# A change to a kernel

A Trainium2 kernel in raw Bass. Each change is traced through the code before it is run; then its result is given, and at the end why.

## The inputs

From the reference program:

~~~python
kernel_name = 'mk_flamingo_gated_d1_seqx_r8_f89d4c'
~~~

The reference program's inputs, by name, type and shape:

~~~text
x: float32 [8, 256, 128]
ctx_768: float32 [8, 64, 96]
mask_BxS2_bk0: bool [8, 64]
g_xattn: float32 [1]
g_ffn: float32 [1]
L0_xattn_W_q: float32 [128, 512]
L0_xattn_W_k: float32 [96, 512]
L0_xattn_W_v: float32 [96, 512]
L0_xattn_W_o: float32 [512, 128]
L0_xattn_b_o: float32 [128]
L0_ffn_Ws1: float32 [128, 512]
L0_ffn_bs1: float32 [512]
L0_ffn_Ws2: float32 [256, 128]
L0_ffn_bs2: float32 [128]
L0_ffn_We1: float32 [12, 128, 768]
L0_ffn_be1: float32 [12, 768]
L0_ffn_We2: float32 [12, 384, 128]
L0_ffn_be2: float32 [12, 128]
L0_ffn_Wr: float32 [128, 12]
L0_ffn_br: float32 [12]
~~~

## The kernel

This version passes the check below. Parts that the changes do not touch are left out, as marked.

~~~python
from contextlib import ExitStack
import concourse.bass as bass
from concourse import mybir
F32 = mybir.dt.float32
BF16 = mybir.dt.bfloat16
F32R = mybir.dt.float32r
I32 = mybir.dt.int32
U32 = mybir.dt.uint32
U8 = mybir.dt.uint8
ALU = mybir.AluOpType
ACT = mybir.ActivationFunctionType
AX = mybir.AxisListType
P = 128
HEADS = 8
DH = 64
TAU = 1.5
EPS = 1e-5
MASKED = -float(2 ** 120)
FOLD_BANK = (6, 7, 2, 3, 5, 7, 5, 7)
NOWHERE = 1 << 20
def flamingo_block(nc, x, ctx, mask, g_xattn, g_ffn, Wq, Wk, Wv, Wo, bo,
                   Ws1, bs1, Ws2, bs2, We1, be1, We2, be2, Wr, br, out):
    B, T, D = x.shape
    KEYS, C = ctx.shape[1:]
    E, _, HE = We1.shape
    HS = Ws1.shape[1]
    HR, HSH = HE // 2, HS // 2
    RC = HR // P
    SC = HSH // P
    TOKENS = B * T
    J = T // P
    NT = B * J
    CAP = TOKENS + P
    ROW = D + 2
    TILES = (2 * TOKENS + E * (P - 1)) // P
    assert D == P and T % P == 0 and HEADS * DH == Wq.shape[1] and HEADS * KEYS == 512
    assert J == 2 and SC == 2 and TILES % 4 == 3 and B % 2 == 0
    slots = nc.dram_tensor("slots", [E * CAP + P, ROW], F32).ap()
    bias_dram = nc.dram_tensor("bias_dram", [E, 3, HE + D], BF16).ap()
    chosen = nc.dram_tensor("chosen", [2 * TOKENS, D], F32).ap()
    with ExitStack() as stack:
        def sb(name, shape, dt=F32):
            return stack.enter_context(nc.sbuf_tensor(name, shape, dt))
        def sem(name):
            return stack.enter_context(nc.semaphore(name))
        bank = [stack.enter_context(nc.psum_tensor(f"bank{i}", [P, 512], F32)) for i in range(8)]
# ... lines 47 to 71 left out
        b2_3 = sb("b2_3", [3, E, D], BF16)
        b_parts = sb("b_parts", [E, 3, HE + D], BF16)
        ident = sb("ident", [P, P])
        before = sb("before", [P, P], BF16)
        ones_b = sb("ones_b", [P, P], BF16)
        one_row = sb("one_row", [1, P], BF16)
        three_rows = sb("three_rows", [3, P], BF16)
# ... lines 79 to 154 left out
        row_i = sb("row_i", [1, TILES], I32)
        tok = sb("tok", [P, 4, ROW])
        tokT = sb("tokT", [P, 2, 2, P], F32R)
        hidT = sb("hidT", [P, 2, HR])
        b1_raw = hidT[0:E, :, :].rearrange("p a n -> p (a n)")
        work = sb("work", [P, 2 * (HE + D)])
        b_rest = work[0:E, :].rearrange("p (a n) -> p a n", a=2)
        gel = work[:, 0:1024].rearrange("p (a n) -> p a n", a=2)
        hid = work[:, 1024:1024 + 2 * HR].rearrange("p (a n) -> p a n", a=2)
        hid_s = (ex, prT[:, :, :, :].rearrange("p j c n -> p j (c n)"))
        ind = shifted[0:1, :, :].rearrange("p j n -> p (j n)")[:, 0:TILES * E].rearrange("p (t e) -> p t e", e=E)
        indc = pr[0:1, :, :].rearrange("p j n -> p (j n)")[:, 0:TILES * E].rearrange("p (t e) -> p t e", e=E)
        meta = sb("meta", [P, 4, 2])
        yt = sb("yt", [P, 4, D])
        ych = m_sb[:, :, :, :].rearrange("p b h (q k) -> p b (h q k)", q=1).rearrange(
            "p b (j k d) -> p b j k d", j=J, k=2)
# ... lines 171 to 179 left out
        cnt_pe cnt_done chain chain_dve apart_dve apart_pool pad_ready table_done pads_stored
        we_hi we_lo_pool we_lo_dve tokT_hi up_pe gel_done hidS_done yS_pe yS_done
        tokT_pe tokT_done meta_done hid_done hidT_pe hidT_done y_pe yt_done
        fin_a fin_done stored""".split()
        S = {n: sem(n) for n in names}
# ... lines 185 to 188 left out
        def steps(eng, body):
            for s in range(4):
                body(s, s % 2)
            with eng.Fori(2, B // 2) as pair:
                body(pair * 2, 0)
                body(pair * 2 + 1, 1)
            body(B, 0)
            body(B + 1, 1)
        def on(s, lag, count=B):
            return not isinstance(s, int) or 0 <= s - lag < count
        def tile_steps(eng, body):
            for i in range(6):
                body(i, i % 4)
            with eng.Fori(1, (TILES - 3) // 4) as turn:
                for n in range(4):
                    body(turn * 4 + (2 + n), (2 + n) % 4)
            for i in range(TILES - 1, TILES + 2):
                body(i, i % 4)
        def since(eng, s, first, semaphore, count):
            if not isinstance(s, int) or s >= first:
                eng.wait_ge(semaphore, count)
        def apart(eng, *waits):
            for semaphore, count in waits:
                eng.wait_ge(semaphore, count)
            eng.sem_inc(S["apart_dve" if eng is nc.vector else "apart_pool"], 1)
        def pick(t, b):
            if isinstance(b, int):
                return t[:, b]
            v = t[:, bass.ds(b, 1)]
            dims = ["c", "d", "e"][:len(v.shape) - 2]
            return v.rearrange(f"p a {' '.join(dims)} -> p (a {dims[0]}) {' '.join(dims[1:])}")
        block = stack.enter_context(nc.Block())
        @block.sync
        def _(sp):
            xv = x.rearrange("b (p j) d -> p b j d", j=J)
            sp.dma_start(wq_sb[:, :, :], Wq.rearrange("d (c n) -> d c n", c=4)).then_inc(S["ld_wq"], 16)
            sp.dma_start(wk_sb[:, :, :], Wk.rearrange("d (c n) -> d c n", c=4)).then_inc(S["ld_wk"], 16)
            sp.dma_start(ctx_sb[:, :, :], ctx.rearrange("b k c -> (b k) c").rearrange("(t p) c -> p t c", p=P)
                         ).then_inc(S["ld_ctx"], 16)
            sp.dma_start(x_sb[:, 0:B, :, :], xv).then_inc(S["ld_x"], 16)
            sp.dma_start(mask_sb[:, :, :], mask.unsqueeze(0)).then_inc(S["ld_mask"], 16)
            sp.dma_start(wv_sb[:, :, :], Wv.rearrange("d (c n) -> d c n", c=4)).then_inc(S["ld_wv"], 16)
            sp.dma_start(wo_sb[:, :, :], Wo.rearrange("(c p) n -> p c n", p=P)).then_inc(S["ld_wo"], 16)
            for dst, src in ((gates[:, 0:1], g_xattn), (gates[:, 1:2], g_ffn), (bo_sb[:, :], bo), (bs2_sb[:, :], bs2),
                             (br_sb[:, :], br)):
                sp.dma_start(dst, src.partition_broadcast(P)).then_inc(S["ld_small"], 16)
            sp.dma_start(wr_sb[:, :], Wr).then_inc(S["ld_wr"], 16)
            sp.dma_start(b1_raw, be1).then_inc(S["ld_be"], 16)
            sp.dma_start(b2_raw[:, :], be2).then_inc(S["ld_be"], 16)
            with nc.allow_non_contiguous_dma(reason="512 biases, one per partition"):
                sp.dma_start(bs1_sb[:, :], bs1.rearrange("(c p) -> p c", p=P)).then_inc(S["ld_ws"], 16)
            sp.dma_start(ws1_sb[:, :], Ws1).then_inc(S["ld_ws"], 16)
            sp.dma_start(ws2_sb[:, :, :], Ws2.rearrange("(c p) n -> p c n", p=P)).then_inc(S["ld_ws"], 16)
            sp.dma_start(we1_sb[:, :, :], We1.rearrange("e d n -> d e n")).then_inc(S["ld_we"], 16)
            sp.dma_start(we2_sb[:, :, :, :], We2.rearrange("e (c p) n -> p e c n", p=P)).then_inc(S["ld_we"], 16)
            sp.wait_ge(S["bias_parts"], 3)
            sp.dma_start(bias_dram, b_parts[:, :, :]).then_inc(S["bias_out"], 16)
            sp.wait_ge(S["bias_out"], 16)
            by_part = bias_dram.rearrange("e t n -> t e n")
            sp.dma_start(b1_3[0:3, :, :], by_part[:, :, 0:HE]).then_inc(S["ld_b3"], 16)
            sp.dma_start(b2_3[0:3, :, :], by_part[:, :, HE:HE + D]).then_inc(S["ld_b3"], 16)
            sp.wait_ge(S["pad_ready"], 1)
            sp.wait_ge(S["consts"], 1)
# ... lines 252 to 260 left out
            def load(k, u):
                since(sp, k, 4, S["tokT_pe"], k - 3)
                since(sp, k, 4, S["meta_done"], k - 3)
                r = nc.values_load(row_i[0:1, bass.ds(k, 1)], engines=(mybir.EngineType.SP,), min_val=0,
                                   max_val=E * CAP, skip_runtime_bounds_check_because="cut at E * CAP")
                sp.dma_start(tok[:, u, :], slots[bass.ds(r, P), :]).then_inc(tile_in[u], 16)
            for k in range(4):
                load(k, k)
# ... lines 269 to 287 left out
        def _(pool):
            g = nc.gpsimd
            g.memset(ident[:, :], 0.0)
            g.memset(before[:, :], 1.0)
            g.memset(pad_row[:, :], 0.0)
            g.memset(one_row[:, :], 1.0)
            g.memset(three_rows[:, :], 1.0)
            g.memset(ones_b[:, :], 1.0)
            g.memset(eps_c[:, :], EPS)
            g.memset(x_sb[:, B:B + 2, :, :], 0.0)
            g.memset(seen[:, 0, :], 0.0)
            g.memset(tri_e[:, :, :], 1.0)
            g.iota(iota_e[:, :], [[1, E]], base=0, channel_multiplier=0, allow_small_or_imprecise_dtypes=True)
            g.iota(base_e[:, :], [[CAP, E]], base=0, channel_multiplier=0, allow_small_or_imprecise_dtypes=True)
            g.iota(tile_no[:, :], [[1, TILES]], base=0, channel_multiplier=0, allow_small_or_imprecise_dtypes=True)
            g.iota(dest_i[:, :, :, :], [[2 * T, B], [2, J], [1, 2]], base=0, channel_multiplier=2 * J
                   ).then_inc(S["chain"], 1)
            pool.wait_ge(S["chain"], 1)
            g.affine_select(out=ident[:, :], in_=ident[:, :], compare_op=ALU.not_equal, fill=1.0, base=0,
                            pattern=[[-1, P]], channel_multiplier=1)
            g.affine_select(out=before[:, :], in_=before[:, :], compare_op=ALU.is_gt, fill=0.0, base=0,
# ... lines 309 to 323 left out
            def step(s, par):
# ... lines 325 to 332 left out
                if on(s, 1):
# ... lines 334 to 340 left out
                    g.tensor_copy(payload[:, q, :, :, D + 1:D + 2].rearrange("p j k o -> p j (k o)").bitcast(I32),
                                  pick(dest_i, b)).then_inc(S["pay_meta"], 1)
                if on(s, 2):
                    b = s - 2
# ... lines 345 to 357 left out
            def tile(i, u):
                if on(i, 0, TILES):
                    free = [] if isinstance(i, int) and i < 4 else [(tile_out[u], (i - u) * 4)]
                    apart(pool, (tile_in[u], (i - u) * 4 + 16), *free)
                    g.tensor_copy(meta[:, u, :].bitcast(I32), tok[:, u, D:D + 2].bitcast(I32)
                                  ).then_inc(S["meta_done"], 1)
                if on(i, 2, TILES):
                    v = (u - 2) % 4
                    apart(pool, (S["yt_done"], i - 1), (S["meta_done"], i - 1))
                    g.indirect_dma_start(
                        out=chosen[:, :],
                        out_offset=bass.IndirectOffsetOnAxis(ap=meta[:, v, 1:2].bitcast(U32), axis=0),
                        in_=yt[:, v, :], in_offset=None, bounds_check=2 * TOKENS - 1, oob_is_err=False
                    ).then_inc(tile_out[v], 16)
            tile_steps(pool, tile)
        @block.scalar
        def _(act):
# ... lines 375 to 392 left out
            act.wait_ge(S["ln1_done"], 1)
            a.activation(y1[:, :, :], ln1[:, :, :], ACT.Exp, scale=-0.5).then_inc(S["y1_done"], 1)
            def keep_scores_fold(h):
                act.wait_ge(S["fold_pe"], h + 1)
                a.activation(m_sb[:, :, h, :], bank[(0, 1, 6, 7)[h % 4]][:, :].rearrange("p (b k) -> p b k", b=B),
                             ACT.Copy).then_inc(S["fold_evac"], 1)
            def keep_heads_fold(q):
                act.wait_ge(S["setup_pe"], 7 + q)
                a.activation(bvo_sb[:, q, :, :], bank[2 + q][0:C, :].rearrange("p (c n) -> p c n", c=4), ACT.Copy
                             ).then_inc(S["setup_act"], 1)
            def keep_values_fold(n):
                act.wait_ge(S["fold_pe"], HEADS + n + 1)
                for half in range(2):
                    ins = a.activation(vw_sb[64:128, n // 2 * 2 + half, :, :],
                                       bank[FOLD_BANK[n]][64 * half:64 * half + 64, :].rearrange(
                                           "p (c n) -> p c n", c=4), ACT.Copy)
                ins.then_inc(S["fold_evac"], 1)
            def high_halves(experts):
                for e in experts:
                    if e == 0:
                        act.wait_ge(S["ld_we"], 32)
                        act.wait_ge(S["xb_done"], B)
                    if (e + 1) * HE > sizes[0]:
                        act.wait_ge(S["scores_pe"], NT)
                    if (e + 1) * HE > sizes[0] + sizes[1]:
                        act.wait_ge(S["pv_pe"], NT)
                    a.activation(we1_hi[:, e, :], we1_sb[:, e, :], ACT.Copy).then_inc(S["we_hi"], 1)
            def normalise(b, par):
                since(act, b, 2, S["xnT_pe"], b - 1)
                for j in range(J):
                    a.activation(xn[:, par, j, :], pick(x_sb, b)[:, j, :], ACT.Identity,
                                 bias=pick(nb1, b)[:, j:j + 1], scale=pick(rs1, b)[:, j:j + 1]
                                 ).then_inc(S["xn_done"], 1)
            def keep_xnT(b, par):
                act.wait_ge(S["xnT_pe"], b + 1)
                since(act, b, 2, S["scores_pe"], (b - 1) * J)
                a.activation(xnT[:, par, :], bank[4][:, 0:J * P], ACT.Copy).then_inc(S["xnT_done"], 1)
            def exponent(s, j):
                act.wait_ge(S["shifted_done"], s * J + (j + 1))
                since(act, s, 1, S["norm_done"], s * J + (j - 1))
                a.activation(ex[:, j, :], shifted[:, j, :], ACT.Exp, scale=DH ** -0.5).then_inc(S["exp_done"], 1)
            def keep_prT(s, j):
                act.wait_ge(S["prT_pe"], s * J + (j + 1))
                since(act, s, 1, S["pv_pe"], s * J + (j - 1))
                a.activation(prT[:, j, :, :], bank[2 + j][:, :].rearrange("p (c n) -> p c n", c=4), ACT.Copy
                             ).then_inc(S["prT_done"], 1)
            keep_scores_fold(1)
# ... lines 440 to 446 left out
            def step(s, par):
                if on(s, 2):
                    act.wait_ge(S["x2T_pe"], s - 1)
                    a.activation(x2T_now[:, par, :], bank[5][:, 0:J * P], ACT.Copy).then_inc(S["x2T_done"], 1)
                if isinstance(s, int) and s == 0:
                    keep_xnT(1, 1)
                    keep_heads_fold(0)
                    keep_heads_fold(1)
                    exponent(0, 0)
                    exponent(0, 1)
                elif isinstance(s, int) and s == 1:
                    keep_values_fold(5)
                    exponent(1, 0)
# ... lines 460 to 466 left out
                if on(s, 2):
                    a.activation(pick(x2T, s - 2), bank[5][:, 0:J * P], ACT.Copy).then_inc(S["x2T_kept"], 1)
                    if isinstance(s, int) and s >= B:
                        high_halves((0, 1, 2) if s == B else (5, 6))
                    act.wait_ge(S["gd_done"], s - 1)
                    a.activation(ge[:, :], gd[:, :], ACT.Exp, scale=1.0 / TAU).then_inc(S["ge_done"], 1)
                    if isinstance(s, int) and s >= B:
                        high_halves((3, 4) if s == B else (7, 8, 9, 10, 11))
                if isinstance(s, int) and s == 0:
                    keep_values_fold(1)
                    keep_values_fold(3)
                if on(s, 0):
                    normalise(s + 2, par)
                    keep_prT(s, 0)
                if on(s, 1):
                    q = 1 - par
                    act.wait_ge(S["mv2_done"], s * J)
                    a.activation(ln2[:, :], mv2[:, :, 1], ACT.Ln, bias=eps_c[:, 0:1]).then_inc(S["ln2_done"], 1)
                    act.wait_ge(S["ln2_done"], s)
                    a.activation(y2[:, :], ln2[:, :], ACT.Exp, scale=-0.5).then_inc(S["y2_done"], 1)
                if on(s, 0):
                    keep_prT(s, 1)
                if on(s, 1):
                    act.wait_ge(S["rs2_done"], s)
                    since(act, s, 3, scat[q], (s - (1 + q)) * (16 * J))
                    for j in range(J):
                        a.activation(payload[:, q, j, :, 0:D], x1[:, q, j, :].unsqueeze(1).to_broadcast([P, 2, D]),
                                     ACT.Identity, bias=nb2[:, j:j + 1], scale=ln2r[:, j:j + 1]
                                     ).then_inc(S["pay_x"], 1)
            steps(act, step)
            for c in range(4):
                for m in range(SC):
                    n = SC * c + m
                    act.wait_ge(S["up_pe"], n + 1)
                    if n >= 2:
                        act.wait_ge(S["hidS_done"], n - 1)
                    a.activation(gel[:, m, :], bank[m][:, :], ACT.Gelu, bias=bs1_sb[:, SC + m:SC + m + 1]
                                 ).then_inc(S["gel_done"], 1)
            U0 = 4 * SC
            def keep_tokT(k, par):
                act.wait_ge(S["tokT_pe"], k + 1)
                act.wait_ge(S["up_pe"], k + (U0 - 1))
                a.activation(tokT[:, par, 0, :], bank[7][:, 0:P], ACT.Copy).then_inc(S["tokT_hi"], 1)
            def tile(i, u):
                par = u % 2
                if on(i, -1, TILES):
                    keep_tokT(i + 1, 1 - par)
                if on(i, 0, TILES):
                    act.wait_ge(S["up_pe"], i + (U0 + 1))
                    if isinstance(i, int) and i < 2:
                        act.wait_ge(S["hidS_done"], U0)
                    else:
                        act.wait_ge(S["hid_done"], i - 1)
                    a.activation(gel[:, par, 0:HR], bank[par][:, 0:HR], ACT.Gelu).then_inc(S["gel_done"], 1)
                if on(i, 2, TILES):
                    v = (u - 2) % 4
                    act.wait_ge(S["y_pe"], i - 1)
                    act.wait_ge(S["meta_done"], i - 1)
                    since(act, i, 6, tile_out[v], (i - (2 + v)) * 4)
                    a.activation(yt[:, v, :], bank[4][:, 0:D], ACT.Copy, scale=meta[:, v, 0:1]
                                 ).then_inc(S["yt_done"], 1)
            keep_tokT(0, 0)
            tile_steps(act, tile)
        @block.vector
        def _(dve):
            v = nc.vector
            dve.wait_ge(S["setup_pe"], 1)
            v.tensor_copy(wqT, bank[0][:, :].rearrange("p (c n) -> p c n", c=4)).then_inc(S["setup_dve"], 1)
            dve.wait_ge(S["setup_pe"], 3)
            v.tensor_copy(ctxT, bank[2][0:C, :]).then_inc(S["setup_dve"], 1)
            v.memset(mv1[:, B:B + 2, :, :], 0.0).then_inc(S["mv1_done"], 1)
            dve.wait_ge(S["ld_x"], 16)
            for t in range(NT):
                v.bn_stats(st1[:, t, :], x_sb[:, t // J, t % J, :]).then_inc(S["st1_done"], 1)
            dve.wait_ge(S["st1_done"], NT)
            for t in range(NT):
                v.bn_aggr(mv1[:, t // J, t % J, :], st1[:, t, :]).then_inc(S["mv1_done"], 1)
            def keep_scores_fold(h):
                dve.wait_ge(S["fold_pe"], h + 1)
                v.tensor_copy(m_sb[:, :, h, :], bank[(0, 1, 6, 7)[h % 4]][:, :].rearrange("p (b k) -> p b k", b=B)
                              ).then_inc(S["fold_evac_dve"], 1)
            dve.wait_ge(S["ld_mask"], 16)
            v.tensor_scalar(mask_add[:, :, :], mask_sb[:, :, :], 0.0, MASKED, ALU.is_equal, ALU.mult
                            ).then_inc(S["mask_done"], 1)
            keep_scores_fold(0)
            dve.wait_ge(S["y1_done"], 1)
            v.tensor_tensor(q1[:, 0, :, :], y1[:, :, :], y1[:, :, :], ALU.mult).then_inc(S["newton1"], 1)
            dve.wait_ge(S["newton1"], 1)
            v.scalar_tensor_tensor(out=q1[:, 1, :, :], in0=mv1[:, :, :, 1], scalar=EPS, in1=q1[:, 0, :, :],
                                   op0=ALU.add, op1=ALU.mult).then_inc(S["newton1"], 1)
# ... lines 557 to 565 left out
            def keep_values_fold(n):
                dve.wait_ge(S["fold_pe"], HEADS + n + 1)
                for half in range(2):
                    ins = v.tensor_copy(vw_sb[0:64, n // 2 * 2 + half, :, :],
                                        bank[FOLD_BANK[n]][64 * half:64 * half + 64, :].rearrange(
                                            "p (c n) -> p c n", c=4))
                ins.then_inc(S["fold_evac_dve"], 1)
            def split_biases():
                dve.wait_ge(S["ld_be"], 32)
                for dst, lo in ((b1_raw, 0), (b2_raw[:, :], HE)):
                    w = HE if lo == 0 else D
                    v.tensor_copy(b_parts[:, 0, lo:lo + w], dst).then_inc(S["bias_rest"], 1)
                dve.wait_ge(S["bias_rest"], 2)
                for dst, lo in ((b1_raw, 0), (b2_raw[:, :], HE)):
                    w = HE if lo == 0 else D
                    v.tensor_tensor(b_rest[:, 0, lo:lo + w], dst, b_parts[:, 0, lo:lo + w], ALU.subtract
                                    ).then_inc(S["bias_rest"], 1)
                dve.wait_ge(S["bias_rest"], 4)
                v.tensor_copy(b_parts[:, 1, :], b_rest[:, 0, :]).then_inc(S["bias_parts"], 1)
                dve.wait_ge(S["bias_parts"], 1)
                v.tensor_tensor(b_rest[:, 1, :], b_rest[:, 0, :], b_parts[:, 1, :], ALU.subtract).then_inc(S["bias_parts"], 1)
                dve.wait_ge(S["bias_parts"], 2)
                v.tensor_copy(b_parts[:, 2, :], b_rest[:, 1, :]).then_inc(S["bias_parts"], 1)
            def step(s, par):
                now, one, two = on(s, 0), on(s, 1), on(s, 2)
                if isinstance(s, int) and s == B:
                    split_biases()
                n = s - 1
                q = 1 - par
                if now:
# ... lines 596 to 599 left out
                    for j in range(J):
                        dve.wait_ge(S["smax_done"], s * J + (j + 1))
                        since(dve, s, 1, S["exp_done"], s * J + (j - 1))
                        v.tensor_tensor(shifted[:, j, :].rearrange("p (h k) -> p h k", h=HEADS), sc[j],
                                        smax[:, par, j, :].unsqueeze(2).to_broadcast([P, HEADS, KEYS]), ALU.subtract
                                        ).then_inc(S["shifted_done"], 1)
                if isinstance(s, int) and s == 1:
                    keep_values_fold(4)
                def sum_exp(j):
                    dve.wait_ge(S["exp_done"], s * J + (j + 1))
                    v.tensor_reduce(ssum[:, par, j, :], ex[:, j, :].rearrange("p (h k) -> p h k", h=HEADS),
                                    AX.X, ALU.add).then_inc(S["ssum_done"], 1)
                def invert_sum(j):
                    dve.wait_ge(S["ssum_done"], s * J + (j + 1))
                    v.reciprocal(srec[:, par, j, :], ssum[:, par, j, :]).then_inc(S["srec_done"], 1)
# ... lines 615 to 626 left out
                if two:
                    apart(dve, (S["top_done"], n * J))
                    for j in range(J):
                        v.max_index(topi[:, j, :], top[:, j, :], lg[:, j, :]).then_inc(S["topi_done"], 1)
                    v.tensor_tensor(gd[:, :], top[:, :, 1], top[:, :, 0], ALU.subtract).then_inc(S["gd_done"], 1)
                if now:
                    sum_exp(1)
# ... lines 634 to 677 left out
                if two:
# ... lines 679 to 688 left out
                    dve.wait_ge(S["gz2_done"], n)
                    since(dve, s, 4, scat[par], (s - (2 + par)) * (16 * J))
                    v.tensor_scalar(payload[:, par, :, 0, D:D + 1].rearrange("p j o -> p (j o)"), gr[:, :], tg[:, 1:2],
                                    None, ALU.mult).then_inc(S["gr_done"], 1)
# ... lines 693 to 708 left out
                if one:
                    dve.wait_ge(S["q2b"], s)
                    v.tensor_scalar(rs2[:, 1, :], rs2[:, 0, :], -0.5, 1.5, ALU.mult, ALU.add).then_inc(S["q2c"], 1)
                    dve.wait_ge(S["q2c"], s)
                    since(dve, s, 2, S["pay_x"], (s - 1) * J)
                    v.tensor_tensor(ln2r[:, :], y2[:, :], rs2[:, 1, :], ALU.mult).then_inc(S["q2d"], 1)
                    dve.wait_ge(S["q2d"], s)
# ... lines 716 to 719 left out
            def link(ins):
                links[0] += 1
                ins.then_inc(S["chain_dve"], 1)
                dve.wait_ge(S["chain_dve"], links[0] - 1)
# ... lines 724 to 739 left out
            link(v.tensor_reduce(row_s[:, :], indc[:, :, :], AX.X, ALU.add))
            link(v.scalar_tensor_tensor(out=row_f[:, :], in0=tile_no[:, :], scalar=float(P), in1=row_s[:, :],
                                        op0=ALU.mult, op1=ALU.add))
            v.tensor_scalar(row_i[:, :], row_f[:, :], float(E * CAP), None, ALU.min).then_inc(S["table_done"], 1)
            def low_halves(e):
                dve.wait_ge(S["we_hi"], e + 1)
                v.tensor_tensor(we1_lo[:, e, :], we1_sb[:, e, :], we1_hi[:, e, :].bitcast(F32), ALU.subtract
                                ).then_inc(S["we_lo_dve"], 1)
            def shared_hidden(c):
                for m in range(SC):
                    n = SC * c + m
                    dve.wait_ge(S["gel_done"], n + 1)
                    if c >= 2:
                        dve.wait_ge(S["yS_pe"], c - 1)
                    v.scalar_tensor_tensor(out=hid_s[c % 2][:, m, :], in0=bank[2 + m][:, :], scalar=bs1_sb[:, m:m + 1],
                                           in1=gel[:, m, :], op0=ALU.add, op1=ALU.mult).then_inc(S["hidS_done"], 1)
            shared_hidden(0)
            for c in range(4):
                if c < 3:
                    shared_hidden(c + 1)
                low_halves(8 + c)
                dve.wait_ge(S["yS_pe"], c + 1)
                if c == 0:
                    dve.wait_ge(S["res0_done"], B)
                o = res[:, 2 * c:2 * c + 2, :, :].rearrange("p b j d -> p (b j d)")
                v.scalar_tensor_tensor(out=o, in0=bank[4][:, :], scalar=tg[:, 1:2], in1=o, op0=ALU.mult, op1=ALU.add
                                       ).then_inc(S["yS_done"], 1)
            U0 = 4 * SC
            def keep_tokT(k, par):
                dve.wait_ge(S["tokT_hi"], k + 1)
                v.tensor_tensor(tokT[:, par, 1, :], bank[7][:, 0:P], tokT[:, par, 0, :].bitcast(F32), ALU.subtract
                                ).then_inc(S["tokT_done"], 1)
            def tile(i, u):
                par = u % 2
                if on(i, -1, TILES):
                    keep_tokT(i + 1, 1 - par)
                if on(i, 1, TILES):
                    dve.wait_ge(S["hidT_pe"], i)
                    since(dve, i, 3, S["y_pe"], i - 2)
                    v.tensor_copy(hidT[:, 1 - par, :], bank[6 - par][:, 0:HR]).then_inc(S["hidT_done"], 1)
                if on(i, 0, TILES):
                    dve.wait_ge(S["gel_done"], i + (U0 + 1))
                    since(dve, i, 2, S["hidT_pe"], i - 1)
                    v.tensor_tensor(hid[:, par, :], bank[2 + par][:, 0:HR], gel[:, par, 0:HR], ALU.mult
                                    ).then_inc(S["hid_done"], 1)
            keep_tokT(0, 0)
            tile_steps(dve, tile)
            for n in range(4):
                w = B // 4
                r = slice(n * w, (n + 1) * w)
                dve.wait_ge(ych_in[n], 16)
                v.tensor_tensor(fin[:, r, :, :], ych[:, r, :, 0, :], ych[:, r, :, 1, :], ALU.add).then_inc(S["fin_a"], 1)
                dve.wait_ge(S["fin_a"], n + 1)
                v.tensor_tensor(fin[:, r, :, :], fin[:, r, :, :], res[:, r, :, :], ALU.add).then_inc(S["fin_done"], 1)
        @block.tensor
        def _(pe):
            t = nc.tensor
            pe.wait_ge(S["consts"], 1)
            pe.wait_ge(S["ld_wq"], 16)
            for c in range(4):
                ins = t.transpose(bank[0][:, c * P:(c + 1) * P], wq_sb[:, c, :], ident[:, :])
            ins.then_inc(S["setup_pe"], 1)
            pe.wait_ge(S["ld_wk"], 16)
            for c in range(4):
                ins = t.transpose(bank[1][:, c * C:(c + 1) * C], wk_sb[:, c, :], ident[0:C, 0:C])
            ins.then_inc(S["setup_pe"], 1)
            pe.wait_ge(S["ld_ctx"], 16)
            for c in range(4):
                ins = t.transpose(bank[2][0:C, c * P:(c + 1) * P], ctx_sb[:, c, :], ident[:, :])
            ins.then_inc(S["setup_pe"], 1)
            pe.wait_ge(S["setup_dve"], 1)
            pe.wait_ge(S["setup_act"], 1)
            for q in range(2):
                for c in range(4):
                    ins = t.matmul(bank[4 + q][0:C, c * P:(c + 1) * P], wkT[64 * q:64 * q + 64, c, :],
                                   wqT[64 * q:64 * q + 64, c, :], start=True, stop=True)
                ins.then_inc(S["setup_pe"], 1)
            pe.wait_ge(S["ld_wv"], 16)
            for c in range(4):
                ins = t.transpose(bank[3][:, c * C:(c + 1) * C], wv_sb[:, c, :], ident[0:C, 0:C])
            ins.then_inc(S["setup_pe"], 1)
            def fold_scores(h):
                if h >= 4:
                    pe.wait_ge(S["fold_evac_dve"] if h % 2 == 0 else S["fold_evac"], (h - 4) // 2 + 1)
                t.matmul(bank[(0, 1, 6, 7)[h % 4]][:, :], a_sb[:, h % 2, h // 2, :], ctxT, start=True, stop=True
                         ).then_inc(S["fold_pe"], 1)
            def fold_heads():
                pe.wait_ge(S["ld_wo"], 16)
                pe.wait_ge(S["setup_act"], 4)
                for q in range(2):
                    for c in range(4):
                        ins = t.matmul(bank[2 + q][0:C, c * P:(c + 1) * P], wvT[64 * q:64 * q + 64, c, :],
                                       wo_sb[64 * q:64 * q + 64, c, :], start=True, stop=True)
                    ins.then_inc(S["setup_pe"], 1)
            def fold_values(n):
                if n >= 5:
                    pe.wait_ge(S["fold_evac_dve"] if n % 2 == 0 else S["fold_evac"], {5: 5, 6: 7, 7: 7}[n])
                t.matmul(bank[FOLD_BANK[n]][:, :], ctxT[:, n // 2 * P:(n // 2 + 1) * P],
                         bvo_sb[:, n % 2, :, :].rearrange("p c n -> p (c n)"), start=True, stop=True
                         ).then_inc(S["fold_pe"], 1)
            def turn_xn(b, par):
                pe.wait_ge(S["xn_done"], b * J + J)
                for j in range(J):
                    ins = t.transpose(bank[4][:, j * P:(j + 1) * P], xn[:, par, j, :], ident[:, :])
                ins.then_inc(S["xnT_pe"], 1)
            def turn_pr(s, j):
                pe.wait_ge(S["norm_done"], (s - 1) * J + (j + 1))
                for c in range(4):
                    ins = t.transpose(bank[2 + j][:, c * P:(c + 1) * P], pr[:, j, c * P:(c + 1) * P], ident[:, :])
                ins.then_inc(S["prT_pe"], 1)
            def attend(s, j):
                if j == 0:
                    since(pe, s, 2, S["x1_done"], s - 1)
                pe.wait_ge(S["prT_done"], (s - 1) * J + (j + 1))
                for c in range(4):
                    ins = t.matmul(bank[6][:, j * D:(j + 1) * D], prT[:, j, c, :], pick(vw_sb, s - 1)[:, c, :],
                                   start=(c == 0), stop=(c == 3))
                ins.then_inc(S["pv_pe"], 1)
            def score(s, par, j):
                since(pe, s, 1, S["shifted_done"], s * J + (j - 1))
                t.matmul(bank[j][:, :], xnT[:, par, j * P:(j + 1) * P],
                         pick(m_sb, s).rearrange("p h k -> p (h k)"), start=True, stop=False)
                t.matmul(bank[j][:, :], one_row[:, :],
                         pick(mask_add, s).unsqueeze(1).to_broadcast([1, HEADS, KEYS]), start=False, stop=True
                         ).then_inc(S["scores_pe"], 1)
            def rank(s, par):
                n = s - 2
                sv = pick(seen, s - 3)
                pe.wait_ge(S["lg_done"], n)
                pe.wait_ge(S["hot_done"], n)
                t.matmul(bank[7][:, 32:32 + E], ones_b[:, :], sv, start=True, stop=False)
                t.matmul(bank[7][:, 32:32 + E], before[:, :], hot[:, 1 - par, 0, :], start=False, stop=True)
                t.matmul(bank[7][:, 32 + E:32 + 2 * E], ones_b[:, :], sv, start=True, stop=False)
                t.matmul(bank[7][:, 32 + E:32 + 2 * E], ones_b[:, :], hot[:, 1 - par, 0, :], start=False, stop=False)
                t.matmul(bank[7][:, 32 + E:32 + 2 * E], before[:, :], hot[:, 1 - par, 1, :], start=False, stop=True
                         ).then_inc(S["pos_pe"], 1)
            def step(s, par):
                if on(s, 0):
                    pe.wait_ge(S["xnT_done"], s + 1)
                    score(s, par, 0)
                    score(s, par, 1)
                if isinstance(s, int) and s == 2:
                    pe.wait_ge(S["fold_evac_dve"], 8)
                    pe.wait_ge(S["fold_evac"], 8)
                if isinstance(s, int) and s == 1:
                    pe.wait_ge(S["fold_evac_dve"], 6)
                    pe.wait_ge(S["fold_evac"], 6)
# ... lines 887 to 890 left out
                if on(s, 1):
                    turn_pr(s, 1)
                if isinstance(s, int) and s == 1:
                    for n in range(4, 8):
                        fold_values(n)
                if on(s, 1):
                    attend(s, 0)
                if on(s, 2):
                    n = s - 1
                    pe.wait_ge(S["pay_x"], n * J)
                    since(pe, s, 3, S["x2T_kept"], n - 1)
                    for j in range(J):
                        ins = t.transpose(bank[5][:, j * P:(j + 1) * P], payload[:, par, j, 0, 0:D], ident[:, :])
                    ins.then_inc(S["x2T_pe"], 1)
                if on(s, 0):
                    turn_xn(s + 1, 1 - par)
                if isinstance(s, int) and s == 0:
                    fold_heads()
                    pe.wait_ge(S["setup_act"], 6)
# ... lines 910 to 913 left out
                if on(s, 2):
                    pe.wait_ge(S["x2T_done"], n)
                    since(pe, s, 3, S["pb_done"], n - 1)
                    for j in range(J):
                        ins = t.matmul(bank[7][:, j * E:(j + 1) * E], x2T_now[:, par, j * P:(j + 1) * P], wr_sb[:, :],
                                       start=True, stop=True)
                    ins.then_inc(S["logits_pe"], 1)
            pe.wait_ge(S["setup_dve"], 2)
# ... lines 922 to 934 left out
            pe.wait_ge(S["pb_done"], B)
            t.matmul(bank[7][:, 64:64 + E], ones_b[:, :], seen[:, B, :], start=True, stop=True).then_inc(S["cnt_pe"], 1)
            pe.wait_ge(S["ld_ws"], 48)
            pe.wait_ge(S["ld_b3"], 32)
            pe.wait_ge(S["x2T_kept"], B)
            pe.wait_ge(S["shifted_done"], NT)
            pe.wait_ge(S["prT_done"], NT)
            def shared_up(c):
                for m in range(SC):
                    n = SC * c + m
                    if n >= 2:
                        pe.wait_ge(S["hidS_done"], n - 1)
                    xt = x2T[:, 2 * c:2 * c + 2, :].rearrange("p b n -> p (b n)")
                    t.matmul(bank[m][:, :], ws1_sb[:, (SC + m) * P:(SC + m + 1) * P], xt, start=True, stop=True)
                    t.matmul(bank[2 + m][:, :], ws1_sb[:, m * P:(m + 1) * P], xt, start=True, stop=True
                             ).then_inc(S["up_pe"], 1)
            shared_up(0)
            for c in range(4):
                if c < 3:
                    shared_up(c + 1)
                pe.wait_ge(S["hidS_done"], SC * (c + 1))
                if c:
                    pe.wait_ge(S["yS_done"], c)
                for n in range(4):
                    for m in range(SC):
                        ins = t.matmul(bank[4][:, n * D:(n + 1) * D], hid_s[c % 2][:, m, n * P:(n + 1) * P], ws2_sb[:, m, :],
                                       start=(m == 0), stop=(m == SC - 1))
                ins.then_inc(S["yS_pe"], 1)
            U0 = 4 * SC
            pe.wait_ge(S["ld_we"], 32)
            pe.wait_ge(S["we_lo_pool"], 8)
            pe.wait_ge(S["we_lo_dve"], 4)
            pe.wait_ge(S["table_done"], 2)
            pe.wait_ge(S["yS_done"], 4)
            pe.wait_ge(S["x1_done"], B)
            pe.wait_ge(S["chain_dve"], 1)
            def turn_tokens(k, u):
                pe.wait_ge(tile_in[u], (k - u) * 4 + 16)
                since(pe, k, 1, S["tokT_done"], k)
                t.transpose(bank[7][:, 0:P], tok[:, u, 0:D], ident[:, :]).then_inc(S["tokT_pe"], 1)
            def expert_of(k):
                return nc.values_load(exp_i[0:1, bass.ds(k, 1)], engines=(mybir.EngineType.PE,), min_val=0,
                                      max_val=E - 1, skip_runtime_bounds_check_because="a count, cut at E - 1")
            def tile(i, u):
                par = u % 2
                if on(i, 0, TILES):
                    e_up = expert_of(i)
                if on(i, -1, TILES):
                    turn_tokens(i + 1, (u + 1) % 4)
                if on(i, 0, TILES):
                    w_hi, w_lo = pick(we1_hi, e_up), pick(we1_lo, e_up)
                    bias = pick(b1_3, e_up)
                    pe.wait_ge(S["tokT_done"], i + 1)
                    if isinstance(i, int) and i < 2:
                        pe.wait_ge(S["hidS_done"], U0)
                    else:
                        pe.wait_ge(S["hid_done"], i - 1)
                    def up(out, cols):
                        t.matmul(out, tokT[:, par, 0, :], w_hi[:, cols], start=True, stop=False)
                        t.matmul(out, tokT[:, par, 0, :], w_lo[:, cols], start=False, stop=False)
                        t.matmul(out, tokT[:, par, 1, :], w_hi[:, cols], start=False, stop=False)
                    up(bank[par][:, 0:HR], slice(HR, HE))
                    t.matmul(bank[par][:, 0:HR], three_rows[:, :], bias[0:3, HR:HE], start=False, stop=True)
                    up(bank[2 + par][:, 0:HR], slice(0, HR))
                if on(i, 2, TILES):
                    e_down = expert_of(i - 2)
                if on(i, 0, TILES):
                    t.matmul(bank[2 + par][:, 0:HR], three_rows[:, :], bias[0:3, 0:HR], start=False, stop=True
                             ).then_inc(S["up_pe"], 1)
                if on(i, 1, TILES):
                    pe.wait_ge(S["hid_done"], i)
                    since(pe, i, 3, S["hidT_done"], i - 2)
                    for c in range(RC):
                        ins = t.transpose(bank[6 - par][:, c * P:(c + 1) * P], hid[:, 1 - par, c * P:(c + 1) * P],
                                          ident[:, :])
                    ins.then_inc(S["hidT_pe"], 1)
                if on(i, 2, TILES):
                    w = pick(we2_sb, e_down)
                    pe.wait_ge(S["hidT_done"], i - 1)
                    since(pe, i, 3, S["yt_done"], i - 2)
                    for c in range(RC):
                        t.matmul(bank[4][:, 0:D], hidT[:, par, c * P:(c + 1) * P], w[:, c, :], start=(c == 0),
                                 stop=False)
                    t.matmul(bank[4][:, 0:D], three_rows[:, :], pick(b2_3, e_down)[0:3, :], start=False, stop=True
                             ).then_inc(S["y_pe"], 1)
            turn_tokens(0, 0)
            tile_steps(pe, tile)
_INS = ["x", "ctx_768", "mask_BxS2_bk0", "g_xattn", "g_ffn", "L0_xattn_W_q", "L0_xattn_W_k", "L0_xattn_W_v",
        "L0_xattn_W_o", "L0_xattn_b_o", "L0_ffn_Ws1", "L0_ffn_bs1", "L0_ffn_Ws2", "L0_ffn_bs2", "L0_ffn_We1",
        "L0_ffn_be1", "L0_ffn_We2", "L0_ffn_be2", "L0_ffn_Wr", "L0_ffn_br"]
def kernel(**inputs):
    import numpy as np
    import concourse.bacc as bacc
    from concourse.bass_utils import run_bass_kernel_spmd
    nc = bacc.Bacc("TRN2", target_bir_lowering=False, num_devices=1)
    arrays, args = {}, []
    for name in _INS:
        a = np.ascontiguousarray(inputs[name])
        arrays[f"in_{name}"] = a
        args.append(nc.dram_tensor(f"in_{name}", a.shape, mybir.dt.from_np(a.dtype), kind="ExternalInput").ap())
    shape = inputs["x"].shape
    out = nc.dram_tensor("out_dram", shape, F32, kind="ExternalOutput").ap()
    flamingo_block(nc, *args, out)
    return run_bass_kernel_spmd(nc, [arrays], core_ids=[0]).results[0]["out_dram"]
~~~

## The check

Each version is built for the chip and then run in the instruction-level simulator with its race detector on. The run must end, and the outputs must be finite and agree with the reference within bounds. A version can fail by a data race, a semaphore race, a deadlock, NaN or inf, wrong values, a read of memory that it has not written, or a refusal by the build. The simulator fills memory that was never written with NaN and refuses most reads of bytes that still belong to an earlier tile.

## Change 1, to the kernel above

~~~diff
--- before.py
+++ after.py
@@ -217,6 +217,8 @@
             v = t[:, bass.ds(b, 1)]
             dims = ["c", "d", "e"][:len(v.shape) - 2]
             return v.rearrange(f"p a {' '.join(dims)} -> p (a {dims[0]}) {' '.join(dims[1:])}")
+        def half(b, par):
+            return b[:, par * P:(par + 1) * P]
         block = stack.enter_context(nc.Block())
         @block.sync
         def _(sp):
@@ -506,7 +508,7 @@
             def keep_tokT(k, par):
                 act.wait_ge(S["tokT_pe"], k + 1)
                 act.wait_ge(S["up_pe"], k + (U0 - 1))
-                a.activation(tokT[:, par, 0, :], bank[7][:, 0:P], ACT.Copy).then_inc(S["tokT_hi"], 1)
+                a.activation(tokT[:, par, 0, :], half(bank[7], par), ACT.Copy).then_inc(S["tokT_hi"], 1)
             def tile(i, u):
                 par = u % 2
                 if on(i, -1, TILES):
@@ -523,7 +525,7 @@
                     act.wait_ge(S["y_pe"], i - 1)
                     act.wait_ge(S["meta_done"], i - 1)
                     since(act, i, 6, tile_out[v], (i - (2 + v)) * 4)
-                    a.activation(yt[:, v, :], bank[4][:, 0:D], ACT.Copy, scale=meta[:, v, 0:1]
+                    a.activation(yt[:, v, :], half(bank[4], par), ACT.Copy, scale=meta[:, v, 0:1]
                                  ).then_inc(S["yt_done"], 1)
             keep_tokT(0, 0)
             tile_steps(act, tile)
@@ -767,7 +769,7 @@
             U0 = 4 * SC
             def keep_tokT(k, par):
                 dve.wait_ge(S["tokT_hi"], k + 1)
-                v.tensor_tensor(tokT[:, par, 1, :], bank[7][:, 0:P], tokT[:, par, 0, :].bitcast(F32), ALU.subtract
+                v.tensor_tensor(tokT[:, par, 1, :], half(bank[7], par), tokT[:, par, 0, :].bitcast(F32), ALU.subtract
                                 ).then_inc(S["tokT_done"], 1)
             def tile(i, u):
                 par = u % 2
@@ -968,10 +970,10 @@
             pe.wait_ge(S["yS_done"], 4)
             pe.wait_ge(S["x1_done"], B)
             pe.wait_ge(S["chain_dve"], 1)
+            pe.wait_ge(S["hidS_done"], 4 * SC)
             def turn_tokens(k, u):
                 pe.wait_ge(tile_in[u], (k - u) * 4 + 16)
-                since(pe, k, 1, S["tokT_done"], k)
-                t.transpose(bank[7][:, 0:P], tok[:, u, 0:D], ident[:, :]).then_inc(S["tokT_pe"], 1)
+                t.transpose(half(bank[7], u % 2), tok[:, u, 0:D], ident[:, :]).then_inc(S["tokT_pe"], 1)
             def expert_of(k):
                 return nc.values_load(exp_i[0:1, bass.ds(k, 1)], engines=(mybir.EngineType.PE,), min_val=0,
                                       max_val=E - 1, skip_runtime_bounds_check_because="a count, cut at E - 1")
@@ -985,10 +987,6 @@
                     w_hi, w_lo = pick(we1_hi, e_up), pick(we1_lo, e_up)
                     bias = pick(b1_3, e_up)
                     pe.wait_ge(S["tokT_done"], i + 1)
-                    if isinstance(i, int) and i < 2:
-                        pe.wait_ge(S["hidS_done"], U0)
-                    else:
-                        pe.wait_ge(S["hid_done"], i - 1)
                     def up(out, cols):
                         t.matmul(out, tokT[:, par, 0, :], w_hi[:, cols], start=True, stop=False)
                         t.matmul(out, tokT[:, par, 0, :], w_lo[:, cols], start=False, stop=False)
@@ -1003,7 +1001,6 @@
                              ).then_inc(S["up_pe"], 1)
                 if on(i, 1, TILES):
                     pe.wait_ge(S["hid_done"], i)
-                    since(pe, i, 3, S["hidT_done"], i - 2)
                     for c in range(RC):
                         ins = t.transpose(bank[6 - par][:, c * P:(c + 1) * P], hid[:, 1 - par, c * P:(c + 1) * P],
                                           ident[:, :])
@@ -1011,11 +1008,10 @@
                 if on(i, 2, TILES):
                     w = pick(we2_sb, e_down)
                     pe.wait_ge(S["hidT_done"], i - 1)
-                    since(pe, i, 3, S["yt_done"], i - 2)
                     for c in range(RC):
-                        t.matmul(bank[4][:, 0:D], hidT[:, par, c * P:(c + 1) * P], w[:, c, :], start=(c == 0),
+                        t.matmul(half(bank[4], par), hidT[:, par, c * P:(c + 1) * P], w[:, c, :], start=(c == 0),
                                  stop=False)
-                    t.matmul(bank[4][:, 0:D], three_rows[:, :], pick(b2_3, e_down)[0:3, :], start=False, stop=True
+                    t.matmul(half(bank[4], par), three_rows[:, :], pick(b2_3, e_down)[0:3, :], start=False, stop=True
                              ).then_inc(S["y_pe"], 1)
             turn_tokens(0, 0)
             tile_steps(pe, tile)
~~~

### Trace

**Step 1, the diff in order.**
- New helper `half(b, par)`: columns `par*128:(par+1)*128` of a bank.
- ACT `keep_tokT`: reads `half(bank[7], par)` instead of columns 0:128.
- ACT `tile`: the `yt` copy reads `half(bank[4], par)`.
- DVE `keep_tokT`: its PSUM operand moves to `half(bank[7], par)`.
- PE prologue: gains `pe.wait_ge(S["hidS_done"], 4 * SC)`, value 8.
- PE `turn_tokens`: loses the `tokT_done >= k` wait and writes `half(bank[7], u % 2)`.
- PE `tile`: loses `hidS_done`/`hid_done >= i - 1` before the up matmuls on banks 0 to 3.
- PE `tile`: loses `hidT_done >= i - 2` before the hidden transposes on banks 5 and 6.
- PE `tile`: loses `yt_done >= i - 2`; the down matmuls write `half(bank[4], par)`.

**Step 2, shapes and parity.** A bank is [128, 512] fp32 and D = P = 128, so the halves are columns 0:128 and 128:256, inside one bank. For token tile k, PE uses `u % 2`, which is k % 2. ACT and DVE are called as `keep_tokT(i + 1, 1 - par)`, again k % 2. In the rolled loop `turn*4 + (2+n)` has the parity of `(2+n) % 4`, so static u agrees with k. For y, PE and ACT both use the par of step i, where tile i-2 is handled. Writers and readers name the same columns. Operand shapes and legality are unchanged.

**Step 3, removed `hid_done` wait.** Can the up matmuls of tile i overwrite banks `par` and `2 + par` before tile i-2 is consumed? Step i-1 on PE executes `pe.wait_ge(S["hid_done"], i)` with its own index, so it waits for i-1, which covers hid of tiles 0 to i-2. At i = 2, step 1 waited for 1: tile 0's hid is read. In a middle trip i = 10, step 9 waited for 9: tile 8's hid is read. The gelu read is covered too, because DVE's hid waits for `gel_done`. For i = 0 and 1 the new prologue wait requires all 8 shared hiddens. Last up, i = TILES-1: step TILES-2 waited for TILES-2. The removal is covered.

**Step 4, removed `hidT_done` wait.** Step i transposes tile i-1 into `bank[6 - par]`, last used by tile i-3. Step i-1 ran `pe.wait_ge(S["hidT_done"], i - 2)`, which says that tile i-3 was copied out. For i = 3, step 2 waited for 1: tile 0 was copied. The last transpose, i = TILES, follows step TILES-1, which has the same wait. Also covered.

**Step 5, bank 7, same columns.** Could transpose k+2 overwrite half k % 2 while tile k is still being read? `turn_tokens(k + 2)` is issued in step k+1, after step k's `pe.wait_ge(S["tokT_done"], i + 1)` with i = k. That counts k+1 subtractions, so tile k was read by DVE, and by ACT before it through `tokT_hi`. No bytes are overwritten early.

The `tokT` buffer is safe as well: ACT's write for k+2 waits for `up_pe >= k + 2 + 7`, which is tile k's up matmuls done, and those came after `tokT_done >= k + 1`.

**Step 6, bank 7, the other half.** What orders PE's write of half 1 against reads of half 0? First trip: `turn_tokens(0, 0)` waits for `tile_in[0] >= 16`, writes columns 0:128 and raises `tokT_pe` to 1. ACT waits for `tokT_pe >= 1` and `up_pe >= 7`, then reads columns 0:128; DVE follows on `tokT_hi >= 1`.

PE enters step 0, loads the expert register, then calls `turn_tokens(1, 1)`. It waits only for `tile_in[1] >= 16`, a load DMA's count, and transposes into columns 128:256 of bank 7. The first wait that mentions `tokT_done` comes later: `pe.wait_ge(S["tokT_done"], i + 1)`.

Can `tile_in[1]` imply the read of tile 0? SP issues the first four loads without waiting for tokens; `since(sp, k, 4, ...)` starts at k = 4. So it implies nothing.

Middle trip, i = 10: PE's last `tokT_done` wait was for 10, covering tiles 0 to 9. `turn_tokens(11, 3)` writes half 1 while ACT and DVE may be reading tile 10 from half 0. `tile_in[3]`'s later value depends on `tokT_pe >= 8` and `meta_done >= 8` for load 11, neither of which says that tile 10 was read.

The Trainium skill's PSUM page states that TensorE writing and VectorE or ScalarE accessing one bank × quadrant at the same time raises `PSUM_COLLISION`, at disjoint columns too, and that the hardware does not arbitrate. All partitions are used, so every quadrant is shared. The removed `since(pe, k, 1, S["tokT_done"], k)` was the line that kept the parties apart. This is an unordered bank conflict.

**Step 7, ACT against DVE on bank 7.** Previously `tokT_pe >= k + 1` implied `tokT_done >= k`. Now ACT's read of tile 1 waits for `tokT_pe >= 2` and `up_pe >= 8`. Neither requires DVE's subtraction of tile 0: transpose 1 is free of it, and `up_pe` 8 comes from the shared phase. So ACT reading half 1 and DVE reading half 0 are unordered too on the first pair. Reads against reads collide by the same page.

**Step 8, bank 4.** Same bytes first: y of tile i-2 at step i reuses the half of tile i-4. Its `yt` copy is issued in ACT step i-2, ahead of gelu i-1 on the strict FIFO queue. PE's `hid_done >= i` needs that gelu, so the older half has been read.

The other half holds tile i-3. Its `yt` copy comes in ACT step i-1 after gelu i-1. At i = 3, PE waits for `hid_done >= 3` and `hidT_done >= 2`; neither needs `yt_done >= 1`. PE may therefore write half 1 of bank 4 while ACT reads tile 0 from half 0. The removed `yt_done >= i - 2` was that order, so this is a second conflict of the same kind.

**Step 9, accumulation bits.** Does `start=True` on one half harm the other? It clears the written bits of the whole bank. However, each y group (RC matmuls plus bias) is contiguous on PE, and the transposes are single writes. No open group is cut, and the data of the other half stays. Values are not altered by this route.

**Step 10, hangs.** Only waits were removed, apart from `hidS_done >= 8`. DVE's `shared_hidden` supplies all 8 from up matmuls already issued, and `yS_done >= 4` stands just before. No cycle appears.

**Step 11, weighing.** The bookkeeping of columns is right, and the `hid` and `hidT` removals are redundant. The halves, however, lie in one bank, and the two removed waits were the bank's only order between PE and its readers. Met first is bank 7: transpose of token tile 1 against ACT's and DVE's reads of tile 0. Bank 4 follows from step 3 on. The missing order holds on every schedule, even if the actual overlap depends on timing. The remaining doubt is whether the detector judges PSUM by bank or only by bytes; by bytes alone the trace finds no fault. The forecast is a data race in the form of a PSUM bank conflict.

Verdict before the run: it fails with a data race (chance of passing: 14 in 100).

### Result

The version failed with a data race.

~~~text
PsumBankConflict: PSUM bank conflict (core 0): Activation READ(bank7) and the earlier PE WRITE(bank7) both use PSUM bank 7, partitions 0-31, and nothing orders them: the earlier instruction is PE instruction #349 and engine Activation is only synchronized with PE instructions through #348.
Prior Instruction I-2557 :  PE Matmult wait:S[tile_loaded1]>=16 out=[dt.float32@bank7_set+128:[[512, 128], [1, 128]]] in=[dt.float32@ident_set:[[128, 128], [1, 128]], dt.float32@tok_set+130:[[520, 128], [1, 128]]] start_tensor_calc=True stop_tensor_calc=True is_transpose=True tile_size=(128, 128) tile_position=(0, 0)  update:S[tokT_pe]++1
Current Instruction I-1053 : ACT Activation wait:S[up_pe]>=7 out=[dt.float32r@tokT_set:[[512, 128], [1, 128]]] in=[dt.float32@bank7_set:[[512, 128], [1, 128]], 0, 1, 0] func=ActivationFunctionType.Copy  update:S[tokT_hi]++1
~~~

## Why change 1 failed

Another version passed the same check. Against the failing version (the hunks that bear on the fault; one other is left out):

~~~diff
--- before.py
+++ after.py
@@ -508,7 +506,7 @@
             def keep_tokT(k, par):
                 act.wait_ge(S["tokT_pe"], k + 1)
                 act.wait_ge(S["up_pe"], k + (U0 - 1))
-                a.activation(tokT[:, par, 0, :], half(bank[7], par), ACT.Copy).then_inc(S["tokT_hi"], 1)
+                a.activation(tokT[:, par, 0, :], bank[5 + 2 * par][:, 0:P], ACT.Copy).then_inc(S["tokT_hi"], 1)
             def tile(i, u):
                 par = u % 2
                 if on(i, -1, TILES):
@@ -525,7 +523,7 @@
                     act.wait_ge(S["y_pe"], i - 1)
                     act.wait_ge(S["meta_done"], i - 1)
                     since(act, i, 6, tile_out[v], (i - (2 + v)) * 4)
-                    a.activation(yt[:, v, :], half(bank[4], par), ACT.Copy, scale=meta[:, v, 0:1]
+                    a.activation(yt[:, v, :], bank[4][:, 0:D], ACT.Copy, scale=meta[:, v, 0:1]
                                  ).then_inc(S["yt_done"], 1)
             keep_tokT(0, 0)
             tile_steps(act, tile)
@@ -769,7 +767,7 @@
             U0 = 4 * SC
             def keep_tokT(k, par):
                 dve.wait_ge(S["tokT_hi"], k + 1)
-                v.tensor_tensor(tokT[:, par, 1, :], half(bank[7], par), tokT[:, par, 0, :].bitcast(F32), ALU.subtract
+                v.tensor_tensor(tokT[:, par, 1, :], bank[5 + 2 * par][:, 0:P], tokT[:, par, 0, :].bitcast(F32), ALU.subtract
                                 ).then_inc(S["tokT_done"], 1)
             def tile(i, u):
                 par = u % 2
@@ -778,7 +776,7 @@
                 if on(i, 1, TILES):
                     dve.wait_ge(S["hidT_pe"], i)
                     since(dve, i, 3, S["y_pe"], i - 2)
-                    v.tensor_copy(hidT[:, 1 - par, :], bank[6 - par][:, 0:HR]).then_inc(S["hidT_done"], 1)
+                    v.tensor_copy(hidT[:, 1 - par, :], bank[6][:, 0:HR]).then_inc(S["hidT_done"], 1)
                 if on(i, 0, TILES):
                     dve.wait_ge(S["gel_done"], i + (U0 + 1))
                     since(dve, i, 2, S["hidT_pe"], i - 1)
@@ -973,7 +971,7 @@
             pe.wait_ge(S["hidS_done"], 4 * SC)
             def turn_tokens(k, u):
                 pe.wait_ge(tile_in[u], (k - u) * 4 + 16)
-                t.transpose(half(bank[7], u % 2), tok[:, u, 0:D], ident[:, :]).then_inc(S["tokT_pe"], 1)
+                t.transpose(bank[5 + 2 * (u % 2)][:, 0:P], tok[:, u, 0:D], ident[:, :]).then_inc(S["tokT_pe"], 1)
             def expert_of(k):
                 return nc.values_load(exp_i[0:1, bass.ds(k, 1)], engines=(mybir.EngineType.PE,), min_val=0,
                                       max_val=E - 1, skip_runtime_bounds_check_because="a count, cut at E - 1")
@@ -999,20 +997,21 @@
                 if on(i, 0, TILES):
                     t.matmul(bank[2 + par][:, 0:HR], three_rows[:, :], bias[0:3, 0:HR], start=False, stop=True
                              ).then_inc(S["up_pe"], 1)
+                if on(i, 2, TILES):
+                    w = pick(we2_sb, e_down)
+                    pe.wait_ge(S["hidT_done"], i - 1)
+                    since(pe, i, 3, S["yt_done"], i - 2)
+                    for c in range(RC):
+                        t.matmul(bank[4][:, 0:D], hidT[:, par, c * P:(c + 1) * P], w[:, c, :], start=(c == 0),
+                                 stop=False)
+                    t.matmul(bank[4][:, 0:D], three_rows[:, :], pick(b2_3, e_down)[0:3, :], start=False, stop=True
+                             ).then_inc(S["y_pe"], 1)
                 if on(i, 1, TILES):
                     pe.wait_ge(S["hid_done"], i)
                     for c in range(RC):
-                        ins = t.transpose(bank[6 - par][:, c * P:(c + 1) * P], hid[:, 1 - par, c * P:(c + 1) * P],
+                        ins = t.transpose(bank[6][:, c * P:(c + 1) * P], hid[:, 1 - par, c * P:(c + 1) * P],
                                           ident[:, :])
                     ins.then_inc(S["hidT_pe"], 1)
-                if on(i, 2, TILES):
-                    w = pick(we2_sb, e_down)
-                    pe.wait_ge(S["hidT_done"], i - 1)
-                    for c in range(RC):
-                        t.matmul(half(bank[4], par), hidT[:, par, c * P:(c + 1) * P], w[:, c, :], start=(c == 0),
-                                 stop=False)
-                    t.matmul(half(bank[4], par), three_rows[:, :], pick(b2_3, e_down)[0:3, :], start=False, stop=True
-                             ).then_inc(S["y_pe"], 1)
             turn_tokens(0, 0)
             tile_steps(pe, tile)
 _INS = ["x", "ctx_768", "mask_BxS2_bk0", "g_xattn", "g_ffn", "L0_xattn_W_q", "L0_xattn_W_k", "L0_xattn_W_v",
~~~

The pair is named. I-2557 writes `bank7_set+128` from `tok_set+130` (ROW = 130) after `tile_loaded1 >= 16`: the transpose of token tile 1. I-1053 reads `bank7_set` from column 0 after `up_pe >= 7`: ACT's `keep_tokT(0, 0)`. Change 1 left both tiles in bank 7, in separate halves, and deleted `since(pe, k, 1, S["tokT_done"], k)`. PE calls `turn_tokens(1, 1)` before its first remaining `tokT_done` wait, and the tile's load does not depend on tile 0's evacuation. ACT's own waits reach only the first transpose, likely #348, while #349 is the second. The bytes differ, the bank does not.

In the original kernel the deleted wait at k = 1 held the transpose until DVE had finished tile 0.

The repair uses `bank[5 + 2 * par]` in both evacuations and the matching bank in `turn_tokens`, so adjacent tiles occupy banks 5 and 7. Hidden transposes move entirely to bank 6, behind the down projection's `hidT_done >= i - 1`. Each token bank is reused two tiles later, after `tokT_done`. This cures the conflict.

The deciding rule, per bank and quadrant, is in the message and the Trainium skill's PSUM page, which says overlapping accesses at disjoint columns raise `PSUM_COLLISION` and spoil data. A run on a chip can therefore end with that error and wrong values whenever the two accesses overlap; it was not run there.

The trace in hindsight. The forecast was right. Step 6 decided it, with the very pair the message names. Step 11 overstates: "the two removed waits were the bank's only order". Step 5 itself shows `tokT_done >= k + 1` ordering tile k before k + 2, and step 8 shows `hid_done` ordering y of tile i-4 up to step TILES. Step 8 is wrong for the last step, i = TILES+1: `on(i, 1, TILES)` is false there, so PE runs no `hid_done` wait. Its last one, for TILES, needs only gelu TILES-1, which ACT issues ahead of the `yt` copy of tile TILES-3 in the same step. So y of tile TILES-1 can overwrite the very columns that this copy still reads, a fault by bytes that the trace missed. Elsewhere only adjacent tiles lost their order.

The result settles step 11's doubt: the check judges by bank. Step 8's bank 4 conflict is likely real but was not reported; the passing version restores `yt_done >= i - 2` and single-slot bank 4, so lacks it. Step 7's ACT/DVE pair is likewise unreported; separate banks 5 and 7 remove it.

To carry over. When a PSUM buffer is doubled inside one bank and the wait on its evacuation is dropped, check order per bank and quadrant between the writer of one half and each reader of the other, since disjoint columns do not protect it.
